# A change to a kernel

A Trainium2 kernel in raw Bass. Each change is traced through the code before it is run; then its result is given, and at the end why.

## The inputs

From the reference program:

~~~python
kernel_name = 'mk_seq_preln_d1_jaxref_r4_00af31'
~~~

The reference program's inputs, by name, type and shape:

~~~text
L0_attn_x: float32 [4, 2048, 256]
L0_attn_Wq: float32 [256, 256]
L0_attn_bq: float32 [256]
L0_attn_Wk: float32 [256, 256]
L0_attn_bk: float32 [256]
L0_attn_Wv: float32 [256, 256]
L0_attn_bv: float32 [256]
L0_attn_Wo: float32 [256, 256]
L0_attn_bo: float32 [256]
L0_ffn_W_r: float32 [256, 256]
L0_ffn_W_k: float32 [256, 256]
L0_ffn_W_v: float32 [256, 256]
L0_ffn_mu_r: float32 [256]
L0_ffn_mu_k: float32 [256]
~~~

## The kernel

This version passes the check below. Parts that the changes do not touch are left out, as marked.

~~~python
from contextlib import ExitStack
import concourse.bass as bass
from concourse import mybir
F32 = mybir.dt.float32
F16 = mybir.dt.float16
I32 = mybir.dt.int32
ALU = mybir.AluOpType
ACT = mybir.ActivationFunctionType
AX = mybir.AxisListType
P = 128
B, N, C, H = 4, 2048, 256, 16
D = C // H
KH = C // P
TB = 512
TT = TB // P
BLOCKS = B * N // TB
BPB = N // TB
G = 4
UNITS = B * H // G
QB = N // TB
ITS = UNITS * QB
CH = N // P
KB = N // TB
PARTS = 2
PAIRS = ((0, 0), (1, 0), (0, 1))
SR = len(PAIRS) * D
MR = SR + PARTS
HALF = P // 2
GP = G // 2
QRING = 4
OUTPUTS = 2 * G
STORES = 4 + 4 + 2
GAIN = 2.0 ** 8
SCALE = float(D) ** 0.5 / GAIN
SHIFT_UNIT = 2.0 ** 14
LEAST = -3.0e38
EPS = 1e-5
RSQRT_SEED = float(0x5F3759DF)
DMA = 16
class Steps:
    CREDIT = 2
    def __init__(self, sem, names):
        self.sem, self.names = sem, names
    def start(self, eng):
        eng.sem_inc(self.sem, self.CREDIT * len(self.names))
    def done(self, ins):
        ins.then_inc(self.sem, 1)
    def done_alone(self, eng):
        eng.sem_inc(self.sem, 1)
    def value(self, block, name):
        return (block + self.CREDIT) * len(self.names) + self.names.index(name) + 1
    def wait(self, eng, block, name):
        eng.wait_ge(self.sem, self.value(block, name))
PAIR_STEPS = ([f"stats{t}" for t in range(2 * TT)] + ["all stats"] + [f"meanvar{t}" for t in range(2 * TT)] +
              ["eps", "shift", "seed"] + [f"newton{n}{s}" for n in range(3) for s in "abc"] +
              [f"norm{t}" for t in range(2 * TT)])
def make_identity(pool, ident, sem):
    pool.memset(ident[:, :], 0.0).then_inc(sem, 1)
    pool.wait_ge(sem, 1)
    pool.affine_select(out=ident[:, :], in_=ident[:, :], compare_op=ALU.not_equal, fill=1.0, base=0,
                       pattern=[[-1, P]], channel_multiplier=1).then_inc(sem, 1)
class AttendInputs:
    K_INC, Q_INC, V_INC = DMA * len(PAIRS) * 2, DMA * len(PAIRS) * 2, DMA
    def __init__(self, ctx, nc, q_d, k_d, kd_d, v_d):
        self.q_d, self.k_d, self.kd_d, self.v_d = q_d, k_d, kd_d, v_d
        self.kd = ctx.enter_context(nc.sbuf_tensor("a_kd", [P, 2, GP, TB], F16))
        self.ks = ctx.enter_context(nc.sbuf_tensor("a_ks", [P, 2, GP, N], F16))
        self.qs = ctx.enter_context(nc.sbuf_tensor("a_qs", [P, QRING, GP * TB], F16))
        self.v_in = ctx.enter_context(nc.sbuf_tensor("a_vin", [P, 2, CH, G * D], F32))
        self.s_k = ctx.enter_context(nc.semaphore("a_s_k"))
        self.s_q = ctx.enter_context(nc.semaphore("a_s_q"))
        self.s_v = ctx.enter_context(nc.semaphore("a_s_v"))
        self.s_unit = ctx.enter_context(nc.semaphore("a_s_unit"))
        self.s_wr = [ctx.enter_context(nc.semaphore(f"p_s_wr{s}")) for s in range(2)]
    def set_unit(self, pool, buf, par):
        pool.memset(self.ks[par * HALF + 32:par * HALF + 64, buf, :, :], SHIFT_UNIT).then_inc(self.s_unit, 1)
        pool.wait_ge(self.s_unit, 2 * buf + par + 1)
    def load_k(self, sp, piece):
        g = piece % G
        for r, (_, a) in enumerate(PAIRS):
            row = (g % 2) * HALF + r * D
            sp.dma_start(self.ks[row:row + D, (piece // G) % 2, g // 2, :],
                         self.k_d[piece // H, (piece // (H // KH)) % KH, a,
                                  bass.ds((piece % (H // KH)) * D, D), :]).then_inc(self.s_k, DMA)
            sp.dma_start(self.kd[row:row + D, (piece // G) % 2, g // 2, :],
                         self.kd_d[piece // H, (piece // (H // KH)) % KH, a,
                                   bass.ds((piece % (H // KH)) * D, D), TB:2 * TB]).then_inc(self.s_k, DMA)
    def load_q(self, sp, it):
        seq, grp, qb = it // (G * QB), (it // QB) % G, it % QB
        src = self.q_d[seq * QB + qb, grp // 2, :, bass.ds((grp % 2) * G * D, G * D), :].rearrange(
            "a (u e d) t -> a e d u t", e=2, d=D)
        for par in range(2):
            for r, (a, _) in enumerate(PAIRS):
                row = par * HALF + r * D
                sp.dma_start(self.qs[row:row + D, it % QRING, :].rearrange("p (u t) -> p u t", u=GP),
                             src[a, par]).then_inc(self.s_q, DMA)
    def load_v(self, sp, piece):
        c = (piece % G) * (CH // G)
        sp.dma_start(self.v_in[:, (piece // G) % 2, bass.ds(c, CH // G), :],
                     self.v_d[piece // G, :, bass.ds(c, CH // G), :]).then_inc(self.s_v, DMA)
    def first(self, sp, n):
        if n == 0:
            sp.wait_ge(self.s_unit, 2)
        else:
            sp.wait_ge(self.s_k, self.K_INC * n)
            sp.wait_ge(self.s_q, self.Q_INC * min(n, QRING - 1))
            sp.wait_ge(self.s_v, self.V_INC * n)
        self.load_k(sp, n)
        if n < QRING - 1:
            self.load_q(sp, n)
        self.load_v(sp, n)
class MixInputs:
    HH = H // KH
    N_IN = 3 * KH
    W = H * N // P
    NW = 4 + 3 + 1
    def __init__(self, ctx, nc, x, num_d, den_d, rden_d, bv, woT, bo, wrT, wkT, wvT, mu_r, mu_k):
        def sb(name, shape):
            return ctx.enter_context(nc.sbuf_tensor(name, shape, F32))
        def sem(name):
            return ctx.enter_context(nc.semaphore(name))
        def two(name, shape):
            return [sb(f"m_{name}{s}", shape) for s in range(2)]
        self.x_v = x.rearrange("b (m t p) c -> (b m) p t c", p=P, t=TT)
        self.num_d, self.den_d, self.rden_d = num_d, den_d, rden_d
        self.weights = {"o": woT, "r": wrT, "k": wkT, "v": wvT}
        self.columns = {"bv": bv, "mr": mu_r, "mk": mu_k}
        self.bo = bo
        self.w_sb = {n: sb(f"m_w{n}", [P, KH, C]) for n in "orkv"}
        self.col = {n: sb(f"m_{n}", [P, KH]) for n in ("bv", "mr", "mk")}
        self.bo_sb = sb("m_bo", [P, C])
        self.bv_sb = sb("m_bvs", [P, KH, P])
        self.x_sb = two("x", [P, TT, C])
        self.num, self.rden, self.hT = (two(n, [P, KH, TB]) for n in ("num", "rden", "hT"))
        self.den, self.inv = sb("m_den", [P, B, self.W]), sb("m_inv", [P, B, self.W])
        self.o_sb = sb("a_o", [P, TB])
        self.s_w, self.s_gate, self.s_inv = sem("m_s_w"), sem("m_s_gate"), sem("m_s_inv")
        self.s_bo, self.s_bias = sem("m_s_bo"), sem("m_s_bias")
        self.s_den, self.s_rden = ([sem(f"m_s_{n}{seq}") for seq in range(B)] for n in ("den", "rden"))
        self.s_in = [sem(f"m_s_in{s}") for s in range(2)]
        self.s_num = sem("a_s_out")
        self.dx = Steps(sem("m_s_dx"), ["x10", "x11"])
        self.pf = Steps(sem("m_s_pf"), ["proj0", "proj"])
        self.gf = Steps(sem("m_s_gf"), ["h0", "h1", "xb"])
    def by_seq(self, t, seq):
        return t[seq].rearrange("h (a w) -> (h a) w", w=self.W)
    def load_constants(self, sp):
        for n, src in self.weights.items():
            sp.dma_start(self.w_sb[n][:, :, :], src.rearrange("(k p) n -> p k n", p=P)).then_inc(self.s_w, DMA)
        for n, src in self.columns.items():
            sp.dma_start(self.col[n][:, :], src).then_inc(self.s_w, DMA)
        sp.dma_start(self.bo_sb[:, :], self.bo.rearrange("(o c) -> o c", o=1).to_broadcast([P, C])
                     ).then_inc(self.s_w, DMA)
    def load_sums(self, sp, seq):
        sp.dma_start(self.den[:, seq, :], self.by_seq(self.den_d, seq)).then_inc(self.s_den[seq], DMA)
    def invert(self, dve, seq):
        dve.wait_ge(self.s_den[seq], DMA)
        dve.reciprocal(self.inv[:, seq, :], self.den[:, seq, :]).then_inc(self.s_inv, 1)
    def store_inverse(self, sp, seq):
        sp.wait_ge(self.s_inv, seq + 1)
        sp.dma_start(self.by_seq(self.rden_d, seq), self.inv[:, seq, :]).then_inc(self.s_rden[seq], DMA)
    def load(self, sp, blk):
        s = blk % 2
        if blk >= 2:
            self.gf.wait(sp, blk - 2, "xb")
            self.dx.wait(sp, blk - 2, "x11")
        tok = bass.ds(blk * TB, TB)
        for k in range(KH):
            sp.dma_start(self.num[s][:, k, :], self.num_d[k * P:(k + 1) * P, tok]).then_inc(self.s_in[s], DMA)
            sp.dma_start(self.rden[s][:, k, :],
                         self.rden_d[blk // BPB, k * self.HH:(k + 1) * self.HH, bass.ds((blk % BPB) * TB, TB)
                                     ].unsqueeze(1).to_broadcast([self.HH, D, TB])).then_inc(self.s_in[s], DMA)
            sp.dma_start(self.x_sb[s][:, 2 * k:2 * k + 2, :], self.x_v[blk, :, 2 * k:2 * k + 2, :]
                         ).then_inc(self.s_in[s], DMA)
    def heads(self, pool, blk):
        s = blk % 2
        pool.wait_ge(self.s_in[s], DMA * self.N_IN * (blk // 2 + 1))
        if blk >= 2:
            self.pf.wait(pool, blk - 2, "proj")
        for k in range(KH):
            self.gf.done(pool.tensor_tensor(self.hT[s][:, k, :], self.num[s][:, k, :],
                                            self.rden[s][:, k, :], ALU.mult))
        if blk == 0:
            pool.wait_ge(self.s_bias, KH + 1)
        self.gf.done(pool.tensor_tensor(self.x_sb[s][:, :, :], self.x_sb[s][:, :, :],
                                        self.bo_sb[:, :].unsqueeze(1).to_broadcast([P, TT, C]), ALU.add))
# ... lines 187 to 189 left out
            dve.tensor_copy(self.bv_sb[:, k, :], self.col["bv"][:, k:k + 1].to_broadcast([P, P])
                            ).then_inc(self.s_bias, 1)
# ... lines 192 to 196 left out
    def add_bias(self, dve, bank):
        dve.wait_ge(self.s_bo, 1)
        dve.tensor_tensor(self.bo_sb[:, :], self.bo_sb[:, :], bank, ALU.add).then_inc(self.s_bias, 1)
def stage_attend(nc, psum, x, wqT, wkT, wvT, bq, bk, q_d, k_d, kd_d, v_d, num_d, den_d, inputs, ahead):
    LEAD = 5
    STEPS = ITS * CH
    GROUPS = STEPS // 4
    FULL, LESS = 8, 7
    LARGER = 5
    PACKS = FULL * LEAD + LESS * (GROUPS - LEAD)
    FILLS = 9
    ST, O, RING, NRING = 0, 4, 5, 3
    TURNED, VALUE = 2, 4
    CHAIN = 4
    TURN = 6
    QUARTET = 4
    FIRST_LEAD = BLOCKS - FULL * LEAD // QUARTET
    with ExitStack() as ctx:
        def sb(name, shape, dt):
            return ctx.enter_context(nc.sbuf_tensor(name, shape, dt))
        def sem(name):
            return ctx.enter_context(nc.semaphore(name))
# ... lines 219 to 227 left out
        x_sb = [sb(f"p_x{s}", [P, TT, C], F32) for s in range(4)]
# ... lines 229 to 231 left out
        parts = [sb(f"p_parts{s}", [P, 4, PARTS, TB], F16) for s in range(2)]
        apart = sb("p_apart", [P, TB // 2], F32)
        kd_parts = [sb(f"p_kd{s}", [P, KH, PARTS, TB // 2], F16) for s in range(2)]
        v_sb = [sb(f"p_v{s}", [P, TT, C], F32) for s in range(2)]
# ... lines 236 to 242 left out
        s_x = [sem(f"p_s_x{s}") for s in range(4)]
        s_wr = inputs.s_wr
        jobs = [("q", 0), ("q", 1), ("k", 0), ("k", 1)]
# ... lines 246 to 249 left out
        av = Steps(sem("p_s_av"), [f"{s}{n}{h}" for n, h in jobs for s in ("full_", "part0_")] + ["v0", "v1"])
        least = Steps(sem("p_s_least"), [f"part1_{n}{h}" for n, h in jobs] +
                      [f"{s}_kd{h}" for h in range(KH) for s in ("apart", "part0", "part1")])
        x_v = x.rearrange("b (m t p) c -> (b m) p t c", p=P, t=TT)
        ks, kd, qs, v_in = inputs.ks, inputs.kd, inputs.qs, inputs.v_in
        v_st = sb("a_vst", [P, CH, G, 32], F32)
        p_sb = sb("a_p", [P, 2, G, TB], F32)
        o_sb = ahead.o_sb
# ... lines 258 to 262 left out
        m_rows = sb("a_mrows", [PARTS * G * TT, P], F16)
        s_id = sem("a_s_id")
        s_one = sem("a_s_one")
        s_k, s_q, s_v = inputs.s_k, inputs.s_q, inputs.s_v
        s_vc = sem("a_s_vc")
        s_st = sem("a_s_st")
        s_exp = sem("a_s_exp")
# ... lines 270 to 276 left out
        s_out = ahead.s_num
        K_INC, Q_INC, V_INC = inputs.K_INC, inputs.Q_INC, inputs.V_INC
        M_INC, OUT_INC = DMA * PARTS * 2, DMA * OUTPUTS
        def after(eng, sem, value):
            if value > 0:
                eng.wait_ge(sem, value)
        def norm_of(blk, t):
            return f"norm{blk % 2 * TT + t}"
        def stored(eng, blk):
            eng.wait_ge(s_wr[blk % 2], DMA * (STORES * (blk // 2 + 1) + 1))
# ... lines 287 to 290 left out
        def first_pack(group):
            return FULL * min(group, LEAD) + LESS * max(group - LEAD, 0)
        def is_larger(n):
            group, k = place(n)
            return group >= LEAD and k == LARGER
        def tile_of(n):
            group, k = place(n)
            if group >= LEAD and k >= LARGER:
                k = 6 if k == LARGER else 5
            return group // 4, (group // 2) % 2, 2 * (group % 2) + k // KB, k % KB
        def turn_before(n):
            group, k = place(n)
            return group // 4 - 1 if group and (group % 4, k) == (0, TURN) else None
        def slot(n, par):
            group, k = place(n)
            return 2 * n + par + max(group // 4 - (group % 4 == 0 and k < TURN), 0)
        def turn_slot(pit):
            return slot(PACKS - 1, 1) + 1 if pit + 1 == ITS else slot(first_pack(4 * (pit + 1)) + TURN, 0) - 1
        def larger_pack(p):
            return first_pack(LEAD + p) + LARGER
        def unit(n, pair):
            return 2 * n + pair + min(n // 4 + 1, GROUPS - LEAD)
        def copy_unit(p):
            return FILLS * p
        def pair_of_banks(u):
            return ST + 2 * (u % 2)
        def bank(n):
            return RING + n % NRING
        def lead_pack(blk, n):
            return (blk - FIRST_LEAD) * QUARTET + n if blk >= FIRST_LEAD else None
        block = ctx.enter_context(nc.Block())
        @block.sync
        def _(sp):
            def load(blk):
                sp.dma_start(x_sb[blk % 4][:, :, :], x_v[blk, :, :, :]).then_inc(s_x[blk % 4], DMA)
            def store(blk):
                s, seq, tb = blk % 2, blk // BPB, blk % BPB
                for n in range(4):
                    sp.dma_start(v_d[seq * 4 + n, :, bass.ds(tb * TT, TT), :],
                                 v_sb[s][:, :, n * G * D:(n + 1) * G * D]).then_inc(s_wr[s], DMA)
                for j, (n, h) in enumerate(jobs):
                    least.wait(sp, blk, f"part1_{n}{h}")
                    dst = (q_d[blk, h] if n == "q" else
                           k_d[seq, h, :, :, bass.ds(tb * TB, TB)])
                    sp.dma_start(dst.rearrange("a p t -> p a t"), parts[s][:, j, :, :]).then_inc(s_wr[s], DMA)
                for h in range(KH):
                    least.wait(sp, blk, f"part1_kd{h}")
                    dst = kd_d[seq, h, :, :, bass.ds(tb * (TB // 2), TB // 2)]
                    sp.dma_start(dst.rearrange("a p t -> p a t"), kd_parts[s][:, h, :, :]).then_inc(s_wr[s], DMA)
            def rows(it):
                sp.wait_ge(s_mx, turn_slot(it) + 1)
                for a in range(PARTS):
                    for par in range(2):
                        row, src = par * HALF + SR + a, (a * 2 + par) * GP * TT
                        sp.dma_start(qs[row:row + 1, it % QRING, :].rearrange("o (n p) -> o n p", p=P),
                                     m_rows[src:src + GP * TT, :]).then_inc(s_mr, DMA)
            def out(it):
                sp.wait_ge(s_oe, it + 1)
                seq, grp, qb = it // (G * QB), (it // QB) % G, it % QB
                for g in range(G):
                    head, row = grp * G + g, 32 * g
                    sp.dma_start(num_d[bass.ds(head * D, D), bass.ds(seq * N + qb * TB, TB)],
                                 o_sb[row:row + D, :]).then_inc(s_out, DMA)
                    sp.dma_start(den_d[seq, bass.ds(head, 1), bass.ds(qb * TB, TB)],
                                 o_sb[row + D:row + D + 1, :]).then_inc(s_out, DMA)
            def body(it):
                sp.wait_ge(s_st, unit(it * CH, 0) + 1)
                sp.wait_ge(s_vc, (it // QB) * CH + CH)
                if it + G < ITS:
                    inputs.load_k(sp, it + G)
                    inputs.load_v(sp, it + G)
                if it + QRING - 1 < ITS:
                    inputs.load_q(sp, it + QRING - 1)
                if it + 1 < ITS:
                    rows(it + 1)
                sp.wait_ge(s_k, K_INC * min(it + G + 1, ITS))
                sp.wait_ge(s_v, V_INC * min(it + G + 1, ITS))
                sp.wait_ge(s_q, Q_INC * min(it + QRING, ITS))
                out(it)
            sp.sem_inc(s_out, DMA)
# ... lines 371 to 374 left out
            for n, src in (("q", wqT), ("k", wkT), ("v", wvT)):
                sp.dma_start(w_sb[n][:, :, :], src.rearrange("(k p) n -> p k n", p=P)).then_inc(s_w, DMA)
            for n, src in enumerate((bq, bk)):
                sp.dma_start(bias[:, n * KH:(n + 1) * KH], src).then_inc(s_w, DMA)
            for blk in range(2, 4):
                load(blk)
            for blk in range(BLOCKS):
                if blk + 4 < BLOCKS:
                    ln.wait(sp, blk // 2, norm_of(blk, TT - 1))
                    load(blk + 4)
                if blk == BLOCKS - 1:
                    rows(0)
                av.wait(sp, blk, "v1")
                if blk == QB:
                    for s in range(2):
                        stored(sp, QB - 2 + s)
                if QB <= blk < QB + G:
                    inputs.first(sp, blk - QB)
                store(blk)
            for blk in range(BLOCKS - 2, BLOCKS):
                stored(sp, blk)
            sp.wait_ge(inputs.s_unit, 4)
            for it in range(ITS):
                if it == ITS - 2:
                    ahead.load_constants(sp)
                    for seq in range(B - 1):
                        ahead.load_sums(sp, seq)
                if it == ITS - 1:
                    for seq in range(B - 1):
                        ahead.store_inverse(sp, seq)
                    for n in range(2):
                        sp.wait_ge(ahead.s_rden[0], DMA)
                        ahead.load(sp, n)
                body(it)
        @block.gpsimd
        def _(pool):
            def lesser_parts(blk, s):
                for j, (n, h) in enumerate(jobs):
                    av.wait(pool, blk, f"part0_{n}{h}")
                    least.done(pool.tensor_tensor(parts[s][:, j, 1, :], full[s][:, j, :],
                                                  parts[s][:, j, 0, :], ALU.subtract))
                for h in range(KH):
                    least.wait(pool, blk, f"part1_k{KH - 1}" if h == 0 else "part1_kd0")
                    k = full[s][:, KH + h, :]
                    least.done(pool.tensor_tensor(apart[:, :], k[:, 0:TB // 2], k[:, TB // 2:TB], ALU.subtract))
                    least.wait(pool, blk, f"apart_kd{h}")
                    least.done(pool.tensor_copy(kd_parts[s][:, h, 0, :], apart[:, :]))
                    least.wait(pool, blk, f"part0_kd{h}")
                    least.done(pool.tensor_tensor(kd_parts[s][:, h, 1, :], apart[:, :], kd_parts[s][:, h, 0, :],
                                                  ALU.subtract))
            def copy_v(u, chunks):
                for c in chunks:
                    if c % (CH // G) == 0:
                        pool.wait_ge(s_v, V_INC * (u * G + c // (CH // G) + 1))
                    after(pool, s_pv, (u * QB - 1) * CH + c + 1)
                    pool.tensor_copy(v_st[:, c, :, 0:D],
                                     v_in[:, u % 2, c, :].rearrange("p (g d) -> p g d", g=G)).then_inc(s_vc, 1)
            ahead.gf.start(pool)
            make_identity(pool, ident, s_id)
            least.start(pool)
            make_identity(pool, turner, s_turner)
            pool.memset(ones[:, :], 1.0).then_inc(s_turner, 1)
            pool.wait_ge(s_turner, 3)
            pool.memset(v_st[:, :, :, :], 0.0).then_inc(s_one, 1)
            pool.wait_ge(s_one, 1)
            pool.memset(v_st[:, :, :, D:D + 1], 1.0).then_inc(s_one, 1)
            pool.wait_ge(s_one, 2)
            for blk in range(BLOCKS):
                lesser_parts(blk, blk % 2)
                if blk < 2 or 5 <= blk < 7:
                    least.wait(pool, blk, f"part1_kd{KH - 1}")
                    inputs.set_unit(pool, int(blk >= 2), (blk + 1) % 2 if blk >= 5 else blk)
                if 10 <= blk < 12:
                    copy_v(0, range((blk - 10) * CH // 2, (blk - 9) * CH // 2))
            for u in range(1, UNITS):
                copy_v(u, range(CH))
            for n in range(2):
                ahead.heads(pool, n)
        @block.scalar
        def _(ac):
            def keep_turned(blk):
                for h in range(KH):
                    pt.wait(ac, blk, f"turned{h}")
                    act.done(ac.copy(xnT[blk % 2][:, h, :], psum[:, TURNED + h, :]))
            def keep_v(blk, half):
                pe.wait(ac, blk, f"v{half}")
                av.done(ac.copy(v_sb[blk % 2][:, 2 * half:2 * half + 2, :].rearrange("p t c -> p (t c)"),
                                psum[:, VALUE, :]))
            def keep_projected(blk):
                s = blk % 2
                stored(ac, blk - 2)
                for j, (n, h) in enumerate(jobs):
                    pe.wait(ac, blk, f"{n}{h}")
                    col = "qk".index(n) * KH + h
                    av.done(ac.activation(full[s][:, j, :], psum[:, j % 2, :], ACT.Identity,
                                          bias=scaled[:, col:col + 1], scale=gain[:, col:col + 1]))
                    av.done(ac.activation(parts[s][:, j, 0, :], psum[:, j % 2, :], ACT.Identity,
                                          bias=scaled[:, col:col + 1], scale=gain[:, col:col + 1]))
            def exp(it, c):
                after(ac, s_pv, it * CH + c - 1)
                for half in range(2):
                    u = unit(it * CH + c, half)
                    at = pair_of_banks(u)
                    ac.wait_ge(s_st, u + 1)
                    ac.activation(p_sb[:, c % 2, 2 * half:2 * half + 2, :], psum[:, at:at + 2, :], ACT.Exp,
                                  scale=SCALE).then_inc(s_exp, 1)
            def copy(p):
                u = copy_unit(p)
                at = pair_of_banks(u)
                ac.wait_ge(s_st, u + 1)
                if p:
                    ac.wait_ge(s_mx, slot(larger_pack(p - 1), 1) + 1)
                ac.activation(copied[:, :, :], psum[:, at:at + 2, :], ACT.Relu).then_inc(s_exp, 1)
            def keep_output(it):
                ac.wait_ge(s_pv, it * CH + CH)
                ac.wait_ge(s_out, it * OUT_INC + DMA)
                ac.copy(o_sb[:, :], psum[:, O, :]).then_inc(s_oe, 1)
            act.start(ac)
            av.start(ac)
            ac.wait_ge(s_w, DMA * 5)
            for n in range(2):
                ac.activation(w_sq[:, n, :, :], w_sb["qk"[n]][:, :, :], ACT.Square).then_inc(s_sq, 1)
            keep_turned(0)
            ac.wait_ge(s_gain, 13)
            for blk in range(BLOCKS):
                keep_projected(blk)
                keep_v(blk, 0)
                if blk + 1 < BLOCKS:
                    keep_turned(blk + 1)
                keep_v(blk, 1)
            for it in range(ITS):
                for c in range(CH):
                    if c % 4 == 0 and it * 4 + c // 4 < GROUPS - LEAD:
                        copy(it * 4 + c // 4)
                    exp(it, c)
                    if c == 0 and it:
                        keep_output(it - 1)
            keep_output(ITS - 1)
# ... lines 513 to 624 left out
            def normalise(blk):
                if blk >= 2:
                    pt.wait(dve, blk - 2, "turned1")
                for t in range(TT):
                    at = blk % 2 * TT + t
                    ln.done(dve.tensor_scalar(xn[blk % 2][:, t, :], x_sb[blk % 4][:, t, :], mv[:, at, 0:1],
                                              y[:, at:at + 1], ALU.subtract, ALU.mult))
            def lead(blk, n):
                if lead_pack(blk, n) is not None:
                    maxima(lead_pack(blk, n))
# ... lines 635 to 675 left out
        def _(te):
# ... lines 677 to 685 left out
            def differences(p):
                u = copy_unit(p)
                pit, pair, t, _ = tile_of(larger_pack(p))
                at = pair * TB + t * P
                after(te, s_exp, u - 1)
                for par in range(2):
                    row = par * HALF
                    mm = te.matmul(psum[:, pair_of_banks(u) + par, :], qs[row:row + SR, pit % QRING, at:at + P],
# ... lines 694 to 848 left out
def stage_mix(nc, psum, inputs, out):
    with ExitStack() as ctx:
        def sb(name, shape):
            return ctx.enter_context(nc.sbuf_tensor(name, shape, F32))
        def sem(name):
            return ctx.enter_context(nc.semaphore(name))
        def two(name, shape):
            return [sb(f"m_{name}{s}", shape) for s in range(2)]
        ident = sb("m_ident", [P, P])
        w_sb, col, x_sb, hT = inputs.w_sb, inputs.col, inputs.x_sb, inputs.hT
# ... lines 859 to 871 left out
        s_out = [sem(f"m_s_out{s}") for s in range(2)]
        dx, pf, gf = inputs.dx, inputs.pf, inputs.gf
# ... lines 874 to 884 left out
        OUT, TURNED, KEY, REC = 0, 2, 4, 6
        block = ctx.enter_context(nc.Block())
        def after(eng, sem, value):
            if value > 0:
                eng.wait_ge(sem, value)
        def rows_of(t):
            return t.rearrange("p t c -> p (t c)")
        def banks(n):
            return psum[:, n:n + 2, :].rearrange("p a c -> p (a c)")
        @block.sync
        def _(sp):
            def back(blk):
                gy.wait(sp, blk, "y")
                sp.dma_start(out_v[blk, :, :, :], y[blk % 2][:, :, :]).then_inc(s_out[blk % 2], DMA)
            sp.wait_ge(inputs.s_num, DMA * (OUTPUTS * ITS + 1))
            inputs.load_sums(sp, B - 1)
            for seq in range(1, B - 1):
                sp.wait_ge(inputs.s_rden[seq], DMA)
            for blk in range(2, 6):
                inputs.load(sp, blk)
            inputs.store_inverse(sp, B - 1)
            sp.wait_ge(inputs.s_rden[B - 1], DMA)
            for blk in range(BLOCKS):
                back(blk)
                if 6 <= blk + 5 < BLOCKS:
                    inputs.load(sp, blk + 5)
            for s in range(2):
                sp.wait_ge(s_out[s], DMA * (BLOCKS // 2))
        @block.gpsimd
        def _(pool):
            def finish(blk):
                vy.wait(pool, blk, "gated")
                gy.done(pool.tensor_tensor(y[blk % 2][:, :, :], y[blk % 2][:, :, :], x1[blk % 4][:, :, :], ALU.add))
            gy.start(pool)
            make_identity(pool, ident, s_id)
            for blk in range(2, 4):
                inputs.heads(pool, blk)
            for blk in range(BLOCKS):
                if blk + 4 < BLOCKS:
                    inputs.heads(pool, blk + 4)
                finish(blk)
        @block.scalar
        def _(ac):
            def normalise(blk):
                ln.wait(ac, blk // 2, "offset")
                if blk >= 2:
                    pt.wait(ac, blk - 2, "turned1")
                for t in range(TT):
                    at_t = blk % 2 * TT + t
                    an.done(ac.activation(xn[blk % 2][:, t, :], x1[blk % 4][:, t, :], ACT.Identity,
                                          bias=work[:, 5, at_t:at_t + 1], scale=work[:, 2, at_t:at_t + 1]))
            def keep_turned(blk):
                s = blk % 2
                for k in range(KH):
                    pt.wait(ac, blk, f"turned{k}")
                    if blk >= 1:
                        vb.wait(ac, blk - 1, "prev")
                    if blk >= 2:
                        vb.wait(ac, blk - 2, f"mr{KH - 1}")
                    at.done(ac.copy(xT[s][:, k, 1:TB + 1], psum[:, TURNED + k, :]))
                for n in ("mk", "mr"):
                    if blk >= 2:
                        (pk if n == "mk" else pr).wait(ac, blk - 2, n[1])
                    for k in range(KH):
                        at.wait(ac, blk, f"xT{k}")
                        at.done(ac.activation(mixed[n][s][:, k, :], xT[s][:, k, 1:TB + 1], ACT.Copy,
                                              scale=col[n][:, k:k + 1]))
            def square(blk):
                pk.wait(ac, blk, "k")
                ab.done(ac.activation(kr[:, :, :], psum[:, KEY:KEY + 2, :], ACT.Relu))
                ab.wait(ac, blk, "relu")
                if blk >= 1:
                    pv.wait(ac, blk - 1, "v")
                ab.done(ac.activation(ka[:, :, :], kr[:, :, :], ACT.Square))
            def keep_gate(blk):
                pr.wait(ac, blk, "r")
                if blk >= 2:
                    vy.wait(ac, blk - 2, "gated")
                ag.done(ac.activation(rows_of(gate[blk % 2]), banks(REC), ACT.Sigmoid))
            for steps in (an, at, ab, ag):
                steps.start(ac)
            for blk in range(2):
                normalise(blk)
            for blk in range(2):
                keep_turned(blk)
            for blk in range(0, BLOCKS, 2):
                more = blk + 2 < BLOCKS
                square(blk)
                keep_gate(blk)
                if more:
                    normalise(blk + 2)
                keep_gate(blk + 1)
                if more:
                    normalise(blk + 3)
                square(blk + 1)
                if more:
                    for n in range(2):
                        keep_turned(blk + 2 + n)
# ... lines 983 to 1138 left out
def build(nc, a):
    dram = nc.dram_tensor
    q_d = dram("q_parts", (BLOCKS, KH, PARTS, P, TB), F16).ap()
    k_d = dram("k_parts", (B, KH, PARTS, P, N), F16).ap()
    kd_d = dram("k_difference_parts", (B, KH, PARTS, P, N // 2), F16).ap()
    v_d = dram("v_rows", (UNITS, P, CH, G * D), F32).ap()
    num_d = dram("numerators", (C, B * N), F32).ap()
    den_d = dram("denominators", (B, H, N), F32).ap()
    rden_d = dram("inverse_denominators", (B, H, N), F32).ap()
    with ExitStack() as ctx:
        psum = ctx.enter_context(nc.psum_tensor("psum", [P, 8, TB], F32))
        attend_inputs = AttendInputs(ctx, nc, q_d, k_d, kd_d, v_d)
        mix_inputs = MixInputs(ctx, nc, a["x"], num_d, den_d, rden_d, a["bv"], a["woT"], a["bo"], a["fwrT"],
                               a["fwkT"], a["fwvT"], a["mu_r"], a["mu_k"])
        stage_attend(nc, psum, a["x"], a["wqT"], a["wkT"], a["wvT"], a["bq"], a["bk"], q_d, k_d, kd_d, v_d,
                     num_d, den_d, attend_inputs, mix_inputs)
        stage_mix(nc, psum, mix_inputs, a["out"])
def kernel(L0_attn_x, L0_attn_Wq, L0_attn_bq, L0_attn_Wk, L0_attn_bk, L0_attn_Wv, L0_attn_bv,
           L0_attn_Wo, L0_attn_bo, L0_ffn_W_r, L0_ffn_W_k, L0_ffn_W_v, L0_ffn_mu_r, L0_ffn_mu_k):
    import concourse.bacc as bacc
    import numpy as np
    from concourse.bass_utils import run_bass_kernel_spmd
    turned = {"wqT": L0_attn_Wq, "wkT": L0_attn_Wk, "wvT": L0_attn_Wv, "woT": L0_attn_Wo,
              "fwrT": L0_ffn_W_r, "fwkT": L0_ffn_W_k, "fwvT": L0_ffn_W_v}
    arrays = {n: np.ascontiguousarray(np.asarray(w).T) for n, w in turned.items()}
    columns = {"bq": L0_attn_bq, "bk": L0_attn_bk, "bv": L0_attn_bv, "mu_r": L0_ffn_mu_r, "mu_k": L0_ffn_mu_k}
    arrays.update({n: np.ascontiguousarray(np.asarray(w).reshape(KH, P).T) for n, w in columns.items()})
    arrays.update(x=np.asarray(L0_attn_x), bo=np.asarray(L0_attn_bo))
    nc = bacc.Bacc("TRN2", target_bir_lowering=False, num_devices=1)
    a = {n: nc.dram_tensor(n, w.shape, mybir.dt.from_np(w.dtype), kind="ExternalInput").ap()
         for n, w in arrays.items()}
    a["out"] = nc.dram_tensor("out", (B, N, C), F32, kind="ExternalOutput").ap()
    build(nc, a)
    return run_bass_kernel_spmd(nc, [arrays], core_ids=[0]).results[0]["out"]
~~~

## The check

Each version is built for the chip and then run in the instruction-level simulator with its race detector on. The run must end, and the outputs must be finite and agree with the reference within bounds. A version can fail by a data race, a semaphore race, a deadlock, NaN or inf, wrong values, a read of memory that it has not written, or a refusal by the build. The simulator fills memory that was never written with NaN and refuses most reads of bytes that still belong to an earlier tile.

## Change 1, to the kernel above

~~~diff
--- before.py
+++ after.py
@@ -28,8 +28,9 @@
 HALF = P // 2
 GP = G // 2
 QRING = 4
-OUTPUTS = 2 * G
-STORES = 4 + 4 + 2
+OUTPUTS = G
+STORES = 4
+LOADS = 2
 GAIN = 2.0 ** 8
 SCALE = float(D) ** 0.5 / GAIN
 SHIFT_UNIT = 2.0 ** 14
@@ -60,7 +61,7 @@
     pool.affine_select(out=ident[:, :], in_=ident[:, :], compare_op=ALU.not_equal, fill=1.0, base=0,
                        pattern=[[-1, P]], channel_multiplier=1).then_inc(sem, 1)
 class AttendInputs:
-    K_INC, Q_INC, V_INC = DMA * len(PAIRS) * 2, DMA * len(PAIRS) * 2, DMA
+    K_INC, Q_INC, V_INC = DMA * LOADS, DMA * len(PAIRS) * 2, DMA
     def __init__(self, ctx, nc, q_d, k_d, kd_d, v_d):
         self.q_d, self.k_d, self.kd_d, self.v_d = q_d, k_d, kd_d, v_d
         self.kd = ctx.enter_context(nc.sbuf_tensor("a_kd", [P, 2, GP, TB], F16))
@@ -68,6 +69,7 @@
         self.qs = ctx.enter_context(nc.sbuf_tensor("a_qs", [P, QRING, GP * TB], F16))
         self.v_in = ctx.enter_context(nc.sbuf_tensor("a_vin", [P, 2, CH, G * D], F32))
         self.s_k = ctx.enter_context(nc.semaphore("a_s_k"))
+        self.s_kd = ctx.enter_context(nc.semaphore("a_s_kd"))
         self.s_q = ctx.enter_context(nc.semaphore("a_s_q"))
         self.s_v = ctx.enter_context(nc.semaphore("a_s_v"))
         self.s_unit = ctx.enter_context(nc.semaphore("a_s_unit"))
@@ -75,16 +77,20 @@
     def set_unit(self, pool, buf, par):
         pool.memset(self.ks[par * HALF + 32:par * HALF + 64, buf, :, :], SHIFT_UNIT).then_inc(self.s_unit, 1)
         pool.wait_ge(self.s_unit, 2 * buf + par + 1)
+    def rows_of_k(self, sp, dst, src, sem):
+        high = len(PAIRS) - 1
+        sp.dma_start(dst[0:high * D], src[0].unsqueeze(0).to_broadcast([high, D, src.shape[-1]])).then_inc(sem, DMA)
+        sp.dma_start(dst[high * D:SR], src[1]).then_inc(sem, DMA)
+    def place_of(self, piece):
+        g = piece % G
+        return (piece // H, (piece // (H // KH)) % KH, bass.ds((piece % (H // KH)) * D, D), (piece // G) % 2,
+                bass.ds((g % 2) * HALF, SR), g // 2)
     def load_k(self, sp, piece):
-        g = piece % G
-        for r, (_, a) in enumerate(PAIRS):
-            row = (g % 2) * HALF + r * D
-            sp.dma_start(self.ks[row:row + D, (piece // G) % 2, g // 2, :],
-                         self.k_d[piece // H, (piece // (H // KH)) % KH, a,
-                                  bass.ds((piece % (H // KH)) * D, D), :]).then_inc(self.s_k, DMA)
-            sp.dma_start(self.kd[row:row + D, (piece // G) % 2, g // 2, :],
-                         self.kd_d[piece // H, (piece // (H // KH)) % KH, a,
-                                   bass.ds((piece % (H // KH)) * D, D), TB:2 * TB]).then_inc(self.s_k, DMA)
+        seq, kh, channels, buf, rows, pair = self.place_of(piece)
+        self.rows_of_k(sp, self.ks[rows, buf, pair, :], self.k_d[seq, kh, :, channels, :], self.s_k)
+    def load_kd(self, sp, piece):
+        seq, kh, channels, buf, rows, pair = self.place_of(piece)
+        self.rows_of_k(sp, self.kd[rows, buf, pair, :], self.kd_d[seq, kh, :, channels, TB:2 * TB], self.s_kd)
     def load_q(self, sp, it):
         seq, grp, qb = it // (G * QB), (it // QB) % G, it % QB
         src = self.q_d[seq * QB + qb, grp // 2, :, bass.ds((grp % 2) * G * D, G * D), :].rearrange(
@@ -95,26 +101,47 @@
                 sp.dma_start(self.qs[row:row + D, it % QRING, :].rearrange("p (u t) -> p u t", u=GP),
                              src[a, par]).then_inc(self.s_q, DMA)
     def load_v(self, sp, piece):
-        c = (piece % G) * (CH // G)
-        sp.dma_start(self.v_in[:, (piece // G) % 2, bass.ds(c, CH // G), :],
-                     self.v_d[piece // G, :, bass.ds(c, CH // G), :]).then_inc(self.s_v, DMA)
-    def first(self, sp, n):
+        c, unit = (piece % G) * (CH // G), piece // G
+        sp.dma_start(self.v_in[:, unit % 2, bass.ds(c, CH // G), :],
+                     self.v_d[unit // G, :, bass.ds(c, CH // G), bass.ds((unit % G) * G * D, G * D)]
+                     ).then_inc(self.s_v, DMA)
+    def first_k(self, sp, n):
         if n == 0:
             sp.wait_ge(self.s_unit, 2)
         else:
             sp.wait_ge(self.s_k, self.K_INC * n)
-            sp.wait_ge(self.s_q, self.Q_INC * min(n, QRING - 1))
+        self.load_k(sp, n)
+    def first_kd(self, sp, n):
+        if n:
+            sp.wait_ge(self.s_kd, self.K_INC * n)
+        self.load_kd(sp, n)
+    def first_q(self, sp, n):
+        if n:
+            sp.wait_ge(self.s_q, self.Q_INC * n)
+        self.load_q(sp, n)
+    def first_v(self, sp, n):
+        if n:
             sp.wait_ge(self.s_v, self.V_INC * n)
-        self.load_k(sp, n)
-        if n < QRING - 1:
-            self.load_q(sp, n)
         self.load_v(sp, n)
+    def first(self, sp, blk):
+        n = blk - QB
+        if n in (0, 1):
+            self.first_k(sp, n)
+        if n in (3, 4):
+            self.first_k(sp, n - 1)
+        if n in (0, 5, 6):
+            self.first_q(sp, max(n - 4, 0))
+        if n in (2, 4):
+            self.first_v(sp, n - 2)
+            self.first_v(sp, n - 1)
+        if n in (7, 8):
+            self.first_kd(sp, 2 * (n - 7))
+            self.first_kd(sp, 2 * (n - 7) + 1)
 class MixInputs:
     HH = H // KH
-    N_IN = 3 * KH
     W = H * N // P
     NW = 4 + 3 + 1
-    def __init__(self, ctx, nc, x, num_d, den_d, rden_d, bv, woT, bo, wrT, wkT, wvT, mu_r, mu_k):
+    def __init__(self, ctx, nc, x, sums_d, rden_d, bv, woT, bo, wrT, wkT, wvT, mu_r, mu_k):
         def sb(name, shape):
             return ctx.enter_context(nc.sbuf_tensor(name, shape, F32))
         def sem(name):
@@ -122,7 +149,7 @@
         def two(name, shape):
             return [sb(f"m_{name}{s}", shape) for s in range(2)]
         self.x_v = x.rearrange("b (m t p) c -> (b m) p t c", p=P, t=TT)
-        self.num_d, self.den_d, self.rden_d = num_d, den_d, rden_d
+        self.sums_d, self.rden_d = sums_d, rden_d
         self.weights = {"o": woT, "r": wrT, "k": wkT, "v": wvT}
         self.columns = {"bv": bv, "mr": mu_r, "mk": mu_k}
         self.bo = bo
@@ -137,13 +164,11 @@
         self.s_w, self.s_gate, self.s_inv = sem("m_s_w"), sem("m_s_gate"), sem("m_s_inv")
         self.s_bo, self.s_bias = sem("m_s_bo"), sem("m_s_bias")
         self.s_den, self.s_rden = ([sem(f"m_s_{n}{seq}") for seq in range(B)] for n in ("den", "rden"))
-        self.s_in = [sem(f"m_s_in{s}") for s in range(2)]
+        self.s_head, self.s_x = ([sem(f"m_s_{n}{s}") for s in range(2)] for n in ("head", "x"))
         self.s_num = sem("a_s_out")
         self.dx = Steps(sem("m_s_dx"), ["x10", "x11"])
         self.pf = Steps(sem("m_s_pf"), ["proj0", "proj"])
         self.gf = Steps(sem("m_s_gf"), ["h0", "h1", "xb"])
-    def by_seq(self, t, seq):
-        return t[seq].rearrange("h (a w) -> (h a) w", w=self.W)
     def load_constants(self, sp):
         for n, src in self.weights.items():
             sp.dma_start(self.w_sb[n][:, :, :], src.rearrange("(k p) n -> p k n", p=P)).then_inc(self.s_w, DMA)
@@ -152,34 +177,39 @@
         sp.dma_start(self.bo_sb[:, :], self.bo.rearrange("(o c) -> o c", o=1).to_broadcast([P, C])
                      ).then_inc(self.s_w, DMA)
     def load_sums(self, sp, seq):
-        sp.dma_start(self.den[:, seq, :], self.by_seq(self.den_d, seq)).then_inc(self.s_den[seq], DMA)
+        sp.dma_start(self.den[:, seq, :], self.sums_d[seq, :, D, :].rearrange("h (a w) -> h a w", w=self.W)
+                     ).then_inc(self.s_den[seq], DMA)
     def invert(self, dve, seq):
         dve.wait_ge(self.s_den[seq], DMA)
         dve.reciprocal(self.inv[:, seq, :], self.den[:, seq, :]).then_inc(self.s_inv, 1)
     def store_inverse(self, sp, seq):
         sp.wait_ge(self.s_inv, seq + 1)
-        sp.dma_start(self.by_seq(self.rden_d, seq), self.inv[:, seq, :]).then_inc(self.s_rden[seq], DMA)
-    def load(self, sp, blk):
-        s = blk % 2
+        sp.dma_start(self.rden_d[seq].rearrange("h (a w) -> (h a) w", w=self.W), self.inv[:, seq, :]
+                     ).then_inc(self.s_rden[seq], DMA)
+    def load_heads(self, sp, blk):
+        s, seq, tok = blk % 2, blk // BPB, bass.ds((blk % BPB) * TB, TB)
         if blk >= 2:
-            self.gf.wait(sp, blk - 2, "xb")
+            self.gf.wait(sp, blk - 2, "h1")
+        for k in range(KH):
+            heads = slice(k * self.HH, (k + 1) * self.HH)
+            sp.dma_start(self.num[s][:, k, :], self.sums_d[seq, heads, 0:D, tok]).then_inc(self.s_head[s], DMA)
+            sp.dma_start(self.rden[s][:, k, :], self.rden_d[seq, heads, tok].unsqueeze(1).to_broadcast(
+                [self.HH, D, TB])).then_inc(self.s_head[s], DMA)
+    def load_x(self, sp, blk):
+        if blk >= 2:
             self.dx.wait(sp, blk - 2, "x11")
-        tok = bass.ds(blk * TB, TB)
-        for k in range(KH):
-            sp.dma_start(self.num[s][:, k, :], self.num_d[k * P:(k + 1) * P, tok]).then_inc(self.s_in[s], DMA)
-            sp.dma_start(self.rden[s][:, k, :],
-                         self.rden_d[blk // BPB, k * self.HH:(k + 1) * self.HH, bass.ds((blk % BPB) * TB, TB)
-                                     ].unsqueeze(1).to_broadcast([self.HH, D, TB])).then_inc(self.s_in[s], DMA)
-            sp.dma_start(self.x_sb[s][:, 2 * k:2 * k + 2, :], self.x_v[blk, :, 2 * k:2 * k + 2, :]
-                         ).then_inc(self.s_in[s], DMA)
+        sp.dma_start(self.x_sb[blk % 2][:, :, :], self.x_v[blk, :, :, :]).then_inc(self.s_x[blk % 2], DMA)
     def heads(self, pool, blk):
         s = blk % 2
-        pool.wait_ge(self.s_in[s], DMA * self.N_IN * (blk // 2 + 1))
+        pool.wait_ge(self.s_head[s], DMA * 2 * KH * (blk // 2 + 1))
         if blk >= 2:
             self.pf.wait(pool, blk - 2, "proj")
         for k in range(KH):
             self.gf.done(pool.tensor_tensor(self.hT[s][:, k, :], self.num[s][:, k, :],
                                             self.rden[s][:, k, :], ALU.mult))
+    def add_to_x(self, pool, blk):
+        s = blk % 2
+        pool.wait_ge(self.s_x[s], DMA * (blk // 2 + 1))
         if blk == 0:
             pool.wait_ge(self.s_bias, KH + 1)
         self.gf.done(pool.tensor_tensor(self.x_sb[s][:, :, :], self.x_sb[s][:, :, :],
@@ -197,7 +227,7 @@
     def add_bias(self, dve, bank):
         dve.wait_ge(self.s_bo, 1)
         dve.tensor_tensor(self.bo_sb[:, :], self.bo_sb[:, :], bank, ALU.add).then_inc(self.s_bias, 1)
-def stage_attend(nc, psum, x, wqT, wkT, wvT, bq, bk, q_d, k_d, kd_d, v_d, num_d, den_d, inputs, ahead):
+def stage_attend(nc, psum, x, wqT, wkT, wvT, bq, bk, q_d, k_d, kd_d, v_d, sums_d, inputs, ahead):
     LEAD = 5
     STEPS = ITS * CH
     GROUPS = STEPS // 4
@@ -263,7 +293,7 @@
         m_rows = sb("a_mrows", [PARTS * G * TT, P], F16)
         s_id = sem("a_s_id")
         s_one = sem("a_s_one")
-        s_k, s_q, s_v = inputs.s_k, inputs.s_q, inputs.s_v
+        s_k, s_kd, s_q, s_v = inputs.s_k, inputs.s_kd, inputs.s_q, inputs.s_v
         s_vc = sem("a_s_vc")
         s_st = sem("a_s_st")
         s_exp = sem("a_s_exp")
@@ -325,18 +355,17 @@
                 sp.dma_start(x_sb[blk % 4][:, :, :], x_v[blk, :, :, :]).then_inc(s_x[blk % 4], DMA)
             def store(blk):
                 s, seq, tb = blk % 2, blk // BPB, blk % BPB
-                for n in range(4):
-                    sp.dma_start(v_d[seq * 4 + n, :, bass.ds(tb * TT, TT), :],
-                                 v_sb[s][:, :, n * G * D:(n + 1) * G * D]).then_inc(s_wr[s], DMA)
-                for j, (n, h) in enumerate(jobs):
-                    least.wait(sp, blk, f"part1_{n}{h}")
-                    dst = (q_d[blk, h] if n == "q" else
-                           k_d[seq, h, :, :, bass.ds(tb * TB, TB)])
-                    sp.dma_start(dst.rearrange("a p t -> p a t"), parts[s][:, j, :, :]).then_inc(s_wr[s], DMA)
-                for h in range(KH):
-                    least.wait(sp, blk, f"part1_kd{h}")
-                    dst = kd_d[seq, h, :, :, bass.ds(tb * (TB // 2), TB // 2)]
-                    sp.dma_start(dst.rearrange("a p t -> p a t"), kd_parts[s][:, h, :, :]).then_inc(s_wr[s], DMA)
+                least.wait(sp, blk, f"part1_q{KH - 1}")
+                sp.dma_start(q_d[blk].rearrange("h a p t -> p (h a) t"), parts[s][:, 0:KH, :, :].rearrange(
+                    "p h a t -> p (h a) t")).then_inc(s_wr[s], DMA)
+                av.wait(sp, blk, "v1")
+                sp.dma_start(v_d[seq, :, bass.ds(tb * TT, TT), :], v_sb[s][:, :, :]).then_inc(s_wr[s], DMA)
+                least.wait(sp, blk, f"part1_k{KH - 1}")
+                sp.dma_start(k_d[seq, :, :, :, bass.ds(tb * TB, TB)].rearrange("h a p t -> p (h a) t"),
+                             parts[s][:, KH:2 * KH, :, :].rearrange("p h a t -> p (h a) t")).then_inc(s_wr[s], DMA)
+                least.wait(sp, blk, f"part1_kd{KH - 1}")
+                sp.dma_start(kd_d[seq, :, :, :, bass.ds(tb * (TB // 2), TB // 2)].rearrange("h a p t -> p (h a) t"),
+                             kd_parts[s][:, :, :, :].rearrange("p h a t -> p (h a) t")).then_inc(s_wr[s], DMA)
             def rows(it):
                 sp.wait_ge(s_mx, turn_slot(it) + 1)
                 for a in range(PARTS):
@@ -348,22 +377,21 @@
                 sp.wait_ge(s_oe, it + 1)
                 seq, grp, qb = it // (G * QB), (it // QB) % G, it % QB
                 for g in range(G):
-                    head, row = grp * G + g, 32 * g
-                    sp.dma_start(num_d[bass.ds(head * D, D), bass.ds(seq * N + qb * TB, TB)],
-                                 o_sb[row:row + D, :]).then_inc(s_out, DMA)
-                    sp.dma_start(den_d[seq, bass.ds(head, 1), bass.ds(qb * TB, TB)],
-                                 o_sb[row + D:row + D + 1, :]).then_inc(s_out, DMA)
+                    sp.dma_start(sums_d[seq, grp * G + g, :, bass.ds(qb * TB, TB)],
+                                 o_sb[32 * g:32 * g + D + 1, :]).then_inc(s_out, DMA)
             def body(it):
                 sp.wait_ge(s_st, unit(it * CH, 0) + 1)
                 sp.wait_ge(s_vc, (it // QB) * CH + CH)
                 if it + G < ITS:
                     inputs.load_k(sp, it + G)
+                    inputs.load_kd(sp, it + G)
                     inputs.load_v(sp, it + G)
                 if it + QRING - 1 < ITS:
                     inputs.load_q(sp, it + QRING - 1)
                 if it + 1 < ITS:
                     rows(it + 1)
                 sp.wait_ge(s_k, K_INC * min(it + G + 1, ITS))
+                sp.wait_ge(s_kd, K_INC * min(it + G + 1, ITS))
                 sp.wait_ge(s_v, V_INC * min(it + G + 1, ITS))
                 sp.wait_ge(s_q, Q_INC * min(it + QRING, ITS))
                 out(it)
@@ -384,12 +412,11 @@
                     load(blk + 4)
                 if blk == BLOCKS - 1:
                     rows(0)
-                av.wait(sp, blk, "v1")
                 if blk == QB:
                     for s in range(2):
                         stored(sp, QB - 2 + s)
-                if QB <= blk < QB + G:
-                    inputs.first(sp, blk - QB)
+                if blk >= QB:
+                    inputs.first(sp, blk)
                 store(blk)
             for blk in range(BLOCKS - 2, BLOCKS):
                 stored(sp, blk)
@@ -404,7 +431,8 @@
                         ahead.store_inverse(sp, seq)
                     for n in range(2):
                         sp.wait_ge(ahead.s_rden[0], DMA)
-                        ahead.load(sp, n)
+                        ahead.load_heads(sp, n)
+                        ahead.load_x(sp, n)
                 body(it)
         @block.gpsimd
         def _(pool):
@@ -450,6 +478,7 @@
                 copy_v(u, range(CH))
             for n in range(2):
                 ahead.heads(pool, n)
+                ahead.add_to_x(pool, n)
         @block.scalar
         def _(ac):
             def keep_turned(blk):
@@ -687,6 +716,7 @@
                 u = copy_unit(p)
                 pit, pair, t, _ = tile_of(larger_pack(p))
                 at = pair * TB + t * P
+                te.wait_ge(s_kd, K_INC * (pit // QB * G + 2 * (pair + 1)))
                 after(te, s_exp, u - 1)
                 for par in range(2):
                     row = par * HALF
@@ -900,14 +930,25 @@
             inputs.load_sums(sp, B - 1)
             for seq in range(1, B - 1):
                 sp.wait_ge(inputs.s_rden[seq], DMA)
-            for blk in range(2, 6):
-                inputs.load(sp, blk)
-            inputs.store_inverse(sp, B - 1)
-            sp.wait_ge(inputs.s_rden[B - 1], DMA)
-            for blk in range(BLOCKS):
+            for blk in range(2, 4):
+                inputs.load_heads(sp, blk)
+            for blk in range(2, 4):
+                inputs.load_x(sp, blk)
+            for blk in range(4, 6):
+                inputs.load_heads(sp, blk)
+            for blk in range(0, BLOCKS, 2):
+                if blk:
+                    back(blk - 1)
+                for n in range(2):
+                    if blk + 4 + n < BLOCKS:
+                        inputs.load_x(sp, blk + 4 + n)
+                    if blk + 6 + n < BLOCKS:
+                        inputs.load_heads(sp, blk + 6 + n)
+                if blk == 0:
+                    inputs.store_inverse(sp, B - 1)
+                    sp.wait_ge(inputs.s_rden[B - 1], DMA)
                 back(blk)
-                if 6 <= blk + 5 < BLOCKS:
-                    inputs.load(sp, blk + 5)
+            back(BLOCKS - 1)
             for s in range(2):
                 sp.wait_ge(s_out[s], DMA * (BLOCKS // 2))
         @block.gpsimd
@@ -919,10 +960,16 @@
             make_identity(pool, ident, s_id)
             for blk in range(2, 4):
                 inputs.heads(pool, blk)
-            for blk in range(BLOCKS):
+                inputs.add_to_x(pool, blk)
+            for blk in range(0, BLOCKS, 2):
+                if blk:
+                    finish(blk - 1)
                 if blk + 4 < BLOCKS:
-                    inputs.heads(pool, blk + 4)
+                    for n in range(4, 6):
+                        inputs.heads(pool, blk + n)
+                        inputs.add_to_x(pool, blk + n)
                 finish(blk)
+            finish(BLOCKS - 1)
         @block.scalar
         def _(ac):
             def normalise(blk):
@@ -1141,17 +1188,16 @@
     q_d = dram("q_parts", (BLOCKS, KH, PARTS, P, TB), F16).ap()
     k_d = dram("k_parts", (B, KH, PARTS, P, N), F16).ap()
     kd_d = dram("k_difference_parts", (B, KH, PARTS, P, N // 2), F16).ap()
-    v_d = dram("v_rows", (UNITS, P, CH, G * D), F32).ap()
-    num_d = dram("numerators", (C, B * N), F32).ap()
-    den_d = dram("denominators", (B, H, N), F32).ap()
+    v_d = dram("v_rows", (B, P, CH, C), F32).ap()
+    sums_d = dram("sums", (B, H, D + 1, N), F32).ap()
     rden_d = dram("inverse_denominators", (B, H, N), F32).ap()
     with ExitStack() as ctx:
         psum = ctx.enter_context(nc.psum_tensor("psum", [P, 8, TB], F32))
         attend_inputs = AttendInputs(ctx, nc, q_d, k_d, kd_d, v_d)
-        mix_inputs = MixInputs(ctx, nc, a["x"], num_d, den_d, rden_d, a["bv"], a["woT"], a["bo"], a["fwrT"],
+        mix_inputs = MixInputs(ctx, nc, a["x"], sums_d, rden_d, a["bv"], a["woT"], a["bo"], a["fwrT"],
                                a["fwkT"], a["fwvT"], a["mu_r"], a["mu_k"])
         stage_attend(nc, psum, a["x"], a["wqT"], a["wkT"], a["wvT"], a["bq"], a["bk"], q_d, k_d, kd_d, v_d,
-                     num_d, den_d, attend_inputs, mix_inputs)
+                     sums_d, attend_inputs, mix_inputs)
         stage_mix(nc, psum, mix_inputs, a["out"])
 def kernel(L0_attn_x, L0_attn_Wq, L0_attn_bq, L0_attn_Wk, L0_attn_bk, L0_attn_Wv, L0_attn_bv,
            L0_attn_Wo, L0_attn_bo, L0_ffn_W_r, L0_ffn_W_k, L0_ffn_W_v, L0_ffn_mu_r, L0_ffn_mu_k):
~~~

### Trace

1. Hunks in diff order.
- Constants: `OUTPUTS = G` (4), `STORES = 4`, `LOADS = 2`; `K_INC` falls from 96 to 32.
- `AttendInputs`: new semaphore `s_kd`. `rows_of_k` loads rows 0:32 by a broadcast DMA and 32:48 by a second. `load_k` counts on `s_k`, `load_kd` on `s_kd`.
- `load_v` reads a new `v_d` layout. `first` is spread over blocks 4 to 12.
- `MixInputs`: `num_d` and `den_d` become `sums_d`; `s_in` splits into `s_head` and `s_x`; `load` and `heads` are split.
- `store`: four DMAs a block, waits moved among them. `out`: one DMA a head. `body`: `load_kd` and a wait on `s_kd`.
- `differences`: a TensorE wait on `s_kd`.
- `stage_mix`: new order on SP and Pool. `build`: new DRAM shapes.

2. Shapes of the merged DMAs. `q_d[blk]` is (2,2,128,512) as h a p t; (h a) merges because h steps two a-steps. `parts[s][:, 0:KH, :, :]` gives [128,4,512]. `k_d` and `kd_d` merge likewise. `v_d[seq, :, ds(tb*4,4), :]` is [128,4,256], equal to `v_sb[s]`. For unit 15, `load_v` reads seq 3, columns 192:256, the last four heads. `sums_d[seq, head, :, ...]` is [17,512] from `o_sb` rows 32g to 32g+16: numerators, then the sum at D. `load_sums` reads index D, [16,8,256] into [128,256]; the earlier `rden` load already pairs a 2-D destination with a 3-D source. All counts agree.

3. Does `rows_of_k` keep the pair rows? `PAIRS` gives k parts 0, 0, 1. Rows 0:32 take `src[0]` twice and rows 32:48 take `src[1]`. Same bytes. The memset of rows 32:64 precedes, by `sp.wait_ge(self.s_unit, 2)` for buffer 0 and `sp.wait_ge(inputs.s_unit, 4)` for buffer 1.

4. `store` counts. q, v, k, kd are four; `stored` expects 4*(blk//2+1)+1 times 16, the unchanged +1 being a start credit in left-out lines. Can store(blk) increment `s_wr` before blk-2 has finished? `part1_q1` of blk needs `part0_q1`, made by ScalarE after `stored(ac, blk - 2)`. Ordered. The v store has `av.wait(sp, blk, "v1")` directly before it, so the removal at the loop head leaves nothing open.

5. `first` by hand, QB = 4. Block 4: `stored` of 2 and 3 covers sequence 0; k0, q0. Block 5: k1. Block 6: v0, v1. Block 7: k2. Block 8: k3, v2, v3. Block 9: q1. Block 10: q2. Block 11: kd0, kd1. Block 12: kd2, kd3. Every piece appears once, and each waits for its predecessors on its own semaphore. Nothing in these calls waits for the last one of each kind.

6. Who waits for the last piece before `body(0)` issues the next DMA on that semaphore? For v: `sp.wait_ge(s_vc, CH)`, and `copy_v(0)` waits for four pieces. Closed. For k: `rows(0)` waits `s_mx` through `turn_slot(0)`, after the maxima of iteration 0 over both head pairs, whose k reads need pieces 0 to 3; the exact waits are left out, but that order is unchanged.

7. For kd: the only readers are the differences. `body(0)` first waits `s_st >= unit(0,0)+1` = 2. Unit 0 is `differences(0)`: larger_pack(0) lies in group 5, so pit = 1, pair = (5//2)%2 = 0, and its new wait is `s_kd >= 32*(0 + 2)` = 64. So pieces 0 and 1 are known landed. `first_kd(3)` waited for 96, so piece 2 is too. Piece 3, issued at block 12, is awaited by nobody up to there: `stored(14)` and `stored(15)` are on `s_wr`, `s_unit` is Pool's, `s_st` and `s_vc` do not depend on it.

8. Then `inputs.load_kd(sp, it + G)` with it = 0 issues piece 4, two DMAs of 16 on the same `s_kd`. The next TensorE wait for pair 1 is `differences(1)`: group 6, pit 1, pair 1, so `s_kd >= 32*4` = 128. It belongs to unit 9, which TensorE reaches well behind the `s_st` value 2 that releases SP. Value 96 is sure; the remaining 32 can come from piece 3's two DMAs or piece 4's two. Does the shared SP queue order them? The Trainium skill's DMA page says completion is not FIFO per issuing engine, and that two DMAs in flight on one semaphore let the wait pass early. Piece 3 fills `kd` buffer 0, rows 64:112, pair 1, which `differences(1)` reads. SP's own `s_kd` wait of 160 comes after the issue of piece 4. Nothing printed closes this.

9. A second instance of the same form: before the change, `first(3)` waited `s_q >= Q_INC*3`, covering q2. Now `first_q(2)` is the last q call and no wait follows it; `body(0)` issues q3 through `load_q(sp, 3)`. Lead packs cover groups 0 to 4, hence only iterations 0 and 1. TensorE's q wait for iteration 2 is in left-out lines, so this stays a likely companion.

10. Later pieces: `body(it)` ends with waits on all of piece it+4, so one kd piece is in flight at a time from then on. The fault is at the handover only.

11. Mix semaphores. Before head block 4 is loaded, `gf.wait(2,"h1")` implies `heads(2)` met its `s_head[0]` value, so there are no shared increments. `load_x(4)` waits `x11` of block 2, after `add_to_x(2)`. Pool's order still yields h0, h1, xb per block. `s_num` expects 16*(4*64+1), matching `out` plus the credit.

12. Mix deadlock. Blk 0 on SP: x4, heads 6, x5, heads 7, the inverse, back(0). Pool: heads 4, x 4, heads 5, x 5, finish(0). x5 needs `x11(3)`, with slot 3 of the four `x1` buffers fresh; heads 5 needs proj(3), in left-out TensorE lines. For blk 2, finish(1) precedes heads 6, freeing `x1` slots 0 and 1. No cycle shows. Head block 12 is loaded after `s_rden[3]` was awaited.

13. Weighing. Layouts and counts hold. The open fault is `s_kd`: piece 4 is issued while piece 3 is awaited by nobody, and TensorE waits for the intermediate value 128. It is met as a semaphore race ahead of any data race on `kd`, with `s_q` perhaps of the same kind. The values would probably be right in simulated time, since piece 3 is issued three blocks earlier. The forecast is that the detector reports the ambiguous wait.

Verdict before the run: it fails with a semaphore race (chance of passing: 27 in 100).

### Result

The version failed with a semaphore race.

~~~text
SemaphoreRace: PE (I-19190) waits for semaphore $101 a_s_kd >= 128, which can be met by SP (I-234) (incremented it to 112), SP (I-235) (incremented it to 128) and also by SP (I-280) (incremented it to 144), SP (I-281) (incremented it to 160): on hardware the wait may pass after either.
~~~

## Trying a fix

Steps 7 and 8 found it. SP's I-234 and I-235, reaching 112 and 128, are piece 3; I-280 and I-281, reaching 144 and 160, are piece 4. PE's 128 comes from `differences(1)`. SP must await piece 3 before `body(0)`; q2, step 9, needs the same.

~~~diff
--- before.py
+++ after.py
@@ -422,4 +422,6 @@
                 stored(sp, blk)
             sp.wait_ge(inputs.s_unit, 4)
+            sp.wait_ge(s_kd, K_INC * G)
+            sp.wait_ge(s_q, Q_INC * (QRING - 1))
             for it in range(ITS):
                 if it == ITS - 2:
~~~

SP now waits for `s_kd` at 128 and `s_q` at 288 before `body(0)`. Exactly four kd pieces and three q loads were issued by then, so both values are reachable, and later increments follow the counted ones. No deadlock arises, since only DMAs already issued are awaited. The remaining risk is a hidden fault in the k handover or in the new order of `stage_mix`, whose TensorE and VectorE waits are left out. Chance of passing: 83 in 100.

The patched version passed the check.

The run confirms that waiting for `s_kd` at 128 before `body(0)` removes the race; nothing was run on a chip. This cures the fault. That q2 "needs the same" was a guess at left-out TensorE lines: no run tested the `s_q` line alone. The k handover still rests on left-out waits; for v, `s_vc` closes it.

## Why change 1 failed

The deciding rule is that an increment which a wait did not count must be ordered after that wait, or after the increments that it counted; piece 4's were ordered after neither. The Trainium skill's DMA page gives the chip's side: two DMAs in flight on one semaphore let a wait pass before the earlier data has landed. Before the change kd shared `s_k`, so the waits behind `rows(0)` likely covered it.

The trace in hindsight. The forecast before the first run was right, and steps 7 and 8 decided it. Step 6 closes `s_k` through waits in left-out lines, and step 9's `s_q` companion rests on left-out lines too; the message names only `s_kd`, so neither is settled by it. The patched version adds a wait for `s_q`, so it does not have the step 9 gap, and none for `s_k` or `s_v`; its pass agrees with step 6. Step 12 also rested on left-out TensorE lines; the patched version keeps that mix order, which settles its deadlock doubt for the simulator.

To carry over. When a prologue of loads is split across semaphores and spread over iterations, take each wait for a value that counts the last prologue DMA on a semaphore but not the steady loop's first DMA on it. That first DMA must be ordered after the counted ones have completed, directly or through another engine's waits, or after the wait itself.
